# A change to a kernel

A Trainium2 kernel in raw Bass. Each change is traced through the code before it is run; then its result is given, and at the end why.

## The inputs

From the reference program:

~~~python
kernel_name = 'mk_adaln_d1_jaxref_r8_8ffec9'
~~~

The reference program's inputs, by name, type and shape:

~~~text
L0_attn_hidden_states: float32 [2, 512, 256]
L0_attn_Wq: float32 [2048, 256]
L0_attn_Wk: float32 [512, 256]
L0_attn_Wv: float32 [512, 256]
L0_attn_Wo: float32 [256, 2048]
L0_ffn_gate_w: float32 [8, 256]
L0_ffn_w1: float32 [704, 256]
L0_ffn_w3: float32 [704, 256]
L0_ffn_w2: float32 [256, 704]
L0_ffn_a1: float32 [8, 16, 256]
L0_ffn_b1: float32 [8, 704, 16]
L0_ffn_a3: float32 [8, 16, 256]
L0_ffn_b3: float32 [8, 704, 16]
L0_ffn_a2: float32 [8, 16, 704]
L0_ffn_b2: float32 [8, 256, 16]
L0_c: float32 [2, 256]
L0_wmod: float32 [256, 1536]
~~~

## The kernel

This version passes the check below. Parts that the changes do not touch are left out, as marked.

~~~python
from contextlib import ExitStack
import numpy as np
import concourse.bass as bass
from concourse import mybir
F32 = mybir.dt.float32
F16 = mybir.dt.float16
I32 = mybir.dt.int32
ALU = mybir.AluOpType
ACT = mybir.ActivationFunctionType
AX = mybir.AxisListType
P = 128
B, S, D = 2, 512, 256
H, KVH, HD = 32, 8, 64
HW = HD // 2
F, E, R = 704, 8, 16
T = S // P
DK = D // P
G = H // KVH
UNITS = B * KVH
HEADS = B * H
# ... lines 21 to 25 left out
LORA_SCALE = 2.0
# ... lines 27 to 33 left out
FULL = F // P
FW = (FULL + 1) * P
# ... lines 36 to 70 left out
def out_bank(n):
    return 7 if n in LATE_OUT else 5
# ... lines 73 to 76 left out
def wait(eng, sem, value):
    if value < 1:
        return
    eng.wait_ge(sem, value)
# ... lines 81 to 83 left out
def block_kernel(nc, x, chunks, cos, sin, cT, wmod, gateT, out, spill):
    ctx = ExitStack()
    with ctx:
# ... lines 87 to 90 left out
        ps = ctx.enter_context(nc.psum_tensor("ps", [P, 8, 512], F32))
        S_BANK, PT_BANK, PV_BANK, MISC_BANK = 0, 2, 5, 6
# ... lines 93 to 102 left out
        c_sb = sb("c_sb", [P, DK, B])
        c_e = sb("c_e", [P, DK, B])
# ... lines 105 to 113 left out
        fsm = sb("fsm", [P, 8, T, E])
        fs1 = sb("fs1", [P, 12, T])
# ... lines 116 to 137 left out
        oT = at_sb("oT", [P, 2, 8, S], F16)
        attention_buffers.close()
        wide = sb("wide", [P, 5, T, P])
# ... lines 141 to 179 left out
        a13_h, a13_l = (ffn_cols(t, 2 * DK * F + 2 * FW, 2 * DK * P).rearrange("p (c k f) -> p c k f", c=2, k=DK)
# ... lines 181 to 189 left out
        maskT = (maskT0, maskT1)
        tm = (tm0, tm1)
# ... lines 192 to 212 left out
        s_done, maxed, exp_done, pt_done, ph_ready, pl_ready, pv_done = (
            sem(k) for k in ("s_done", "maxed", "exp_done", "pt_done", "ph_ready", "pl_ready", "pv_done"))
        rsum_ready, normed, onh_ready, onl_ready = (sem(k) for k in ("rsum_ready", "normed", "onh_ready", "onl_ready"))
        oT_landed = [sem(f"oT_landed{i}") for i in range(8)]
        op_done, op_added = sem("op_done"), sem("op_added")
        dve_passed, sp_passed = sem("dve_passed"), sem("sp_passed")
        res_mul, res_add, r_mul, r_add = sem("res_mul"), sem("res_add"), sem("r_mul"), sem("r_add")
        fs = {k: sem("f_" + k) for k in (
            "h2", "gate_mm", "lg", "v1", "eq", "rv", "fi", "oh1", "mk2", "v2", "eq2", "rv2", "fi2", "oh2",
            "dv", "ex", "den", "w1", "w2", "wide", "dwide", "mT_mm", "mT", "t_mm", "tm", "tmh", "tml", "tmd_l", "tmd_dve",
            "h2h", "h2l", "h_mm", "silu", "p", "a", "ah", "al", "al_last", "g", "g_last", "gh", "oh_d", "m_mean", "gl", "d_mm", "z_mm", "zm", "u", "uh", "ul",
            "w2_mm", "o_mm", "og", "o")}
# ... lines 225 to 307 left out
        def _(pe):
            pe.wait_ge(c_silu, 1)
            pe.wait_ge(ld_mod, 16)
            def modulation(chs):
                for ch in chs:
                    for k in range(DK):
                        mm = pe.matmul(ps[:, PV_BANK, 2 * ch:2 * ch + 2], wm[:, ch // 4, k, ch % 4 * P:(ch % 4 + 1) * P],
# ... lines 315 to 318 left out
            def transpose_rows(k, bank, buf, done, count):
                for t in range(T):
                    if k == 0:
                        pe.wait_ge(xn_ready, count + t + 1)
                    mm = pe.transpose(ps[:, bank, t * P:(t + 1) * P], buf[:, t, k * P:(k + 1) * P], ident[:, :])
# ... lines 324 to 326 left out
            def mm3(o, lh, ll, rh, rl, first, last):
                pe.matmul(o, lh, rh, start=first, stop=False)
                pe.matmul(o, lh, rl, start=False, stop=False)
                return pe.matmul(o, ll, rh, start=False, stop=last)
            def project(step):
# ... lines 332 to 351 left out
                if kind == "v":
                    t = 2 * part + s
                    c = slice(t * P, (t + 1) * P)
                    for k in range(DK):
                        w = slice(k * 256, (k + 1) * 256)
                        mm = mm3(ps[:, bank, s * 256:(s + 1) * 256], hT_h[:, b, k, c], hT_l[:, b, k, c],
                                 w_h[:, ch, w], w_l[:, ch, w], k == 0, k == DK - 1)
                else:
                    w = slice(s * 256 + part * P, s * 256 + (part + 1) * P)
                    mm = mm3(ps[:, bank, :], w_h[:, ch, w], w_l[:, ch, w], hT_h[:, b, s, :], hT_l[:, b, s, :],
# ... lines 362 to 364 left out
            def scores(m, f):
# ... lines 366 to 374 left out
                wait(pe, maxed, 3 * m + f - 1)
                off = 0
                for qt in FILLS[f]:
# ... lines 378 to 381 left out
                    mm = pe.matmul(ps[:, bank, off:off + w], qT[:, q_slot(u, j), c], kT_l[:, sg % 2, kv, 0:w],
                                   start=False, stop=True)
                    off += w
                mm.then_inc(s_done, 1)
            def transpose_probs(m):
                wait(pe, pl_ready, 2 * m - 1)
                if m == 0:
                    pe.wait_ge(hh_ready, 2 * DK)
                for i, qt in enumerate((3, 2, 0, 1)):
                    if i == 1:
                        wait(pe, pl_ready, 2 * m)
                    pe.wait_ge(exp_done, 4 * m + i + 1)
                    for kt in range(qt + 1):
                        c = ROW_OFF[qt] + kt * P
                        mm = pe.transpose(ps[:, PT_BANK + c // 512, c % 512:c % 512 + P], prob[:, m % 2, c:c + P], ident[:, :])
                    if i in (0, 3):
                        mm.then_inc(pt_done, 1)
            def values(m):
                u = m // G
                sg, kv = u // 4, u % 4
                pe.wait_ge(pl_ready, 2 * m + 2)
                pe.wait_ge(vl_ready, 4 // 2 * (sg + 1))
                wait(pe, normed, m)
                if m in (3, 5):
                    pe.wait_ge(g_ready, m // 2)
                if m > 10 and out_bank(m - 1) == PV_BANK:
                    pe.wait_ge(op_added, (m - 9) // 2)
                for qt in range(T):
                    at = qt * (HD + 1)
                    for kt in range(qt + 1):
                        c = ROW_OFF[qt] + kt * P
                        first, last = kt == 0, kt == qt
                        pe.matmul(ps[:, PV_BANK, at:at + HD + 1], ph[:, m % 2, c:c + P], vh[:, sg % 2, kt, kv, :],
                                  start=first, stop=False)
                        pe.matmul(ps[:, PV_BANK, at:at + HD], ph[:, m % 2, c:c + P], vl[:, sg % 2, kt, kv, :],
                                  start=False, stop=False)
                        mm = pe.matmul(ps[:, PV_BANK, at:at + HD + 1], pl[:, m % 2, c:c + P], vh[:, sg % 2, kt, kv, :],
                                       start=False, stop=last)
                mm.then_inc(pv_done, 1)
            def output(w, t, bank):
                b = w // 4
                if t == 0:
                    for p in range(4 * w, 4 * w + 4):
                        pe.wait_ge(oT_landed[p % 8], 32 * (p // 8 + 1))
                    pe.wait_ge(wl_ready, CHUNK_OF["o", 2 * (w % 4) + 1] + 1)
                for i in range(4):
                    p = 4 * w + i
                    ch, at = CHUNK_OF["o", p % 16 // 2], p % 2 * D
                    c = slice(t * P, (t + 1) * P)
                    mm = mm3(ps[:, bank, 0:D], oT[:, 0, p % 8, c], oT[:, 1, p % 8, c],
                             w_h[:, ch, at:at + D], w_l[:, ch, at:at + D], i == 0, i == 3)
                mm.then_inc(op_done, 1)
# ... lines 434 to 441 left out
            def gates_transposed(i, bank):
                pe.wait_ge(g_wide, i + 1)
                for c in range(2 * B):
                    mm = pe.transpose(ps[:, bank, c * P:(c + 1) * P], (gwide, gwide2)[i][:, c, :], ident[:, :])
                mm.then_inc(g_mm, 1)
            def gate_logits(b):
                pe.wait_ge(fs["h2"], 2 * (b + 1))
                if b == 0:
                    pe.wait_ge(fs["h2h"], 2)
                else:
                    pe.wait_ge(fs["h2h"], 2 * B)
                for t in range(T):
                    for k in range(DK):
# ... lines 455 to 463 stand in the diff
                    scores(n + 2, 2)
                steps = range(steps_before(n), steps_before(n + 1))
                for step in steps[:1]:
                    project(step)
                if n in (2, 4):
                    pe.wait_ge(normed, n + 1)
                    gates_transposed(n // 2 - 1, PV_BANK)
                if n == 55:
                    pe.wait_ge(raw_out, RAW_COUNT[-1])
                    transpose_rows(0, 6, xn_f[:, 0:T], xnT_mm, B * T)
                    transpose_rows(1, 7, xn_f[:, 0:T], xnT_mm, B * T)
                if n == 60:
                    pe.wait_ge(ld_ffn, 16)
# ... lines 477 to 483 stand in the diff
                        pe.wait_ge(op_added, (n - 10) // 2)
                        if n == LATE_OUT[0]:
                            pe.wait_ge(fs["h2h"], DK)
                    output((n - 10) // 8, (n - 10) % 8 // 2, out_bank(n))
                for step in steps[1:]:
                    project(step)
                if n + 3 < HEADS:
                    scores(n + 3, 1)
            def mask_transposes(b, which):
                for i in which:
                    if i < 2:
                        pe.wait_ge(fs["wide"], 2 * b + i + 1)
                    else:
                        pe.wait_ge(fs[("dwide", "w1", "w2")[i - 2]], b + 1)
                    if b == 1:
                        if i == 0:
                            pe.wait_ge(fs["p"], 2 * (FT - 2))
                        elif i == 3:
# ... lines 502 to 513 stand in the diff
                    mm.then_inc(fs["mT_mm"], 1)
            def lora_inputs(b, cs):
# ... lines 516 to 528 stand in the diff
                i = b * FT + f
                bank = 2 * (i % 2)
                if i == 0:
# ... lines 532 to 538 stand in the diff
                        pe.wait_ge(fs["mT"], 5 * B)
                if f < 2:
                    pe.wait_ge(fs["h2l"], 2 * (b + 1))
                fc = slice(f * P, (f + 1) * P)
                if f == FULL:
                    for k in range(DK):
                        mm3(ps[:, bank, :], w13e_h[:, k, :], w13e_l[:, k, :], hT_h[:, b, k, :], hT_l[:, b, k, :], k == 0, False)
                else:
                    for c in range(2):
                        for k in range(DK):
                            mm3(ps[:, bank + c, :], w13_h[:, c, k, fc], w13_l[:, c, k, fc],
                                hT_h[:, b, k, :], hT_l[:, b, k, :], k == 0, False)
            def h_lora(b, f):
                i = b * FT + f
                bank = 2 * (i % 2)
                if f == 0:
                    pe.wait_ge(fs["tmh"], (2, 7)[b])
                    pe.wait_ge(fs["tml"], 2 * b + 2)
                fc = slice(f * P, (f + 1) * P)
                for c in range(2):
                    mm = mm3(ps[:, bank + (c if f < FULL else 0), :], b13_h[:, c, fc], b13_l[:, c, fc],
                             tm_h[:, b, c, :], tm_l[:, b, c, :], False, f < FULL or c == 1)
                    mm.then_inc(fs["h_mm"], 1)
            def h_second(b, f):
# ... lines 563 to 570 left out
                for c in range(2):
                    o = ps[:, bank + (c if f < FULL else 0), :]
                    for l, r in ((b13_h, tm_h), (b13_h, tm_l), (b13_l, tm_h)):
                        mm = pe.matmul(o, l[:, c, fc], r[:, b, 2 + c, :], start=False, stop=(l is b13_l),
                                       skip_group_check=True)
                    mm.then_inc(fs["d_mm"], 1)
            def z_product(b, f):
                m, i = min(P, F - f * P), b * FT + f
                for s in range(2):
# ... lines 580 to 583 left out
                    if f == 0 and s == 0:
                        pe.wait_ge(late_l, LATE_CHUNKS)
                        pe.wait_ge(fs["mT"] if b == 0 else fs["zm"], 5 if b == 0 else 2)
                    mm = mm3(ps[:, 4 + s, :], a2_h[0:m, f, :], a2_l[0:m, f, :], av_h[0:m, i % 2, s, :], av_l[0:m, i % 2, s, :],
                             f == 0, f == FT - 1)
                    mm.then_inc(fs["z_mm"], 1)
            def w2_product(b, t, f):
# ... lines 591 to 593 left out
                for l, r in ((gsum_h, w2_h), (gsum_h, w2_l), (gsum_l, w2_h)):
                    mm = pe.matmul(ps[:, 6 + t // 2, at:at + D], l[0:m, f, c], r[0:m, f, :],
                                   start=(t % 2 == 0 and f == 0 and l is gsum_h and r is w2_h), stop=False, skip_group_check=True)
                if f == FT - 1:
                    mm.then_inc(fs["w2_mm"], 1)
# ... lines 599 to 602 left out
            def b2_product(b, t):
                at, c = t % 2 * D, slice(t * P, (t + 1) * P)
                pe.wait_ge(fs["ul"], 1 if b == 0 else 2 + t // 2)
                for l, r in ((u_h, b2_h), (u_h, b2_l), (u_l, b2_h)):
                    mm = pe.matmul(ps[:, 6 + t // 2, at:at + D], l[:, c], r, start=False, stop=(l is u_l),
# ... lines 608 to 631 stand in the diff
                        if b > 0 or f > 0:
                            h_base(b, f + 1)
                            h_lora(b, f + 1)
                        if b == 0 and f == 2:
                            pe.wait_ge(op_added, 4 * W + 4)
                            for k in range(DK):
                                transpose_rows(k, 6 + k, xn_f[:, T:2 * T], xnT_mm, (B + 1) * T)
                        if b == 0 and f == 4:
                            mask_transposes(1, (0,))
                    elif b == 0:
                        h_base(1, 0)
                        lora_inputs(1, (0,))
# ... lines 644 to 647 left out
                    if b == 0 and f == 0:
                        h_lora(0, 1)
                    if b == 0 and f == 4:
                        mask_transposes(1, (1,))
                    if b == 0 and f == 5:
                        lora_inputs(1, (1,))
                    if f > 0:
                        z_product(b, f - 1)
                    elif b > 0:
# ... lines 657 to 661 left out
                    if b == 0:
                        if f == 2:
                            gate_logits(1)
                        if f == 4:
                            pe.wait_ge(fs["lg"], 2)
                            w2_products(0, (0,))
                            mask_transposes(1, (2,))
                            w2_products(0, (1,))
                        if f == 5:
                            w2_products(0, (2,))
                            mask_transposes(1, (3,))
                            w2_products(0, (3,))
                            mask_transposes(1, (4,))
                            h_lora(1, 0)
# ... lines 676 to 685 left out
        def _(act):
            act.dma_start(c_sb[:, :, :], cT).then_inc(ld_c, 16)
# ... lines 688 to 693 left out
            act.activation(c_e[:, :, :], c_sb[:, :, :], ACT.Exp, scale=-1.0).then_inc(c_exp, 1)
# ... lines 695 to 697 left out
            def modulate(b, bank0):
                for k in range(DK):
# ... lines 700 to 702 left out
                    act.activation(hT[:, k, :], ps[:, bank0 + k, :], ACT.Identity, bias=modT[:, k, b:b + 1],
                                   scale=modT[:, 2 + k, b:b + 1]).then_inc(hT_ready, 1)
                    act.activation(hT_h[:, b, k, :], ps[:, bank0 + k, :], ACT.Identity, bias=modT[:, k, b:b + 1],
                                   scale=modT[:, 2 + k, b:b + 1]).then_inc(hh_ready, 1)
            def chunk_high(i):
                act.wait_ge(ld_w[i % WSLOTS], 16 * (i // WSLOTS + 1))
                act.activation(w_h[:, i, :], wst[:, i % WSLOTS, :], ACT.Copy).then_inc(wh_ready, 1)
            def late_high(i):
                act.wait_ge(ld_late, 16 * LATE_CHUNKS)
                act.wait_ge(proj_done, len(TILES))
                act.activation(w_h[:, i, :], late_stage(i), ACT.Copy).then_inc(late_h, 1)
            def rotated_high(it):
                rotated(act, it)
                wait(act, spilled[it % 2], 16 * (it // 2))
                act.activation(rot_h[:, it % 2, :, :], rot[:, it % 2, :, :], ACT.Copy).then_inc(rot_high, 1)
            def tile_out(i):
                kind, n, part, it = TILES[i]
                act.wait_ge(proj_done, i + 1)
                bank = {6: 0, 7: 1}.get(i, MISC_BANK + i % 2)
                if kind == "v":
                    if part == 0:
                        wait(act, pv_done, 16 * (n - 1))
                    act.activation(vh[:, n % 2, 2 * part:2 * part + 2, :, 0:HD],
                                   ps[:, bank, :].rearrange("p (t h c) -> p t h c", t=2, h=4), ACT.Copy).then_inc(vh_ready, 1)
                else:
                    if part == 0:
                        rotated(act, it - 2)
                    act.activation(raw[:, it % 2, part, :], ps[:, bank, :], ACT.Copy).then_inc(raw_out, 1)
            def exps(m, qts):
                for qt in qts:
                    act.wait_ge(maxed, 3 * m + (2, 3, 2, 1)[qt])
                    c = slice(ROW_OFF[qt], ROW_OFF[qt] + (qt + 1) * P)
                    act.activation(prob[:, m % 2, c], prob[:, m % 2, c], ACT.Exp, bias=least[:, m % 2, qt:qt + 1],
                                   scale=-1.0).then_inc(exp_done, 1)
            def probs_high(m, part):
                act.wait_ge(pt_done, 2 * m + part + 1)
                wait(act, pv_done, m - 1)
                c = PARTS[part]
                act.activation(ph[:, m % 2, c], ps[:, PT_BANK:PT_BANK + 3, :].rearrange("p a b -> p (a b)")[:, c],
                               ACT.Copy, scale=PROB_SCALE).then_inc(ph_ready, 1)
            def output_high(p):
                act.wait_ge(normed, 2 * p + 2)
                if p >= 2:
                    act.wait_ge(oT_landed[(p - 2) % 8], 32 * ((p - 2) // 8 + 1))
                act.activation(on_h[:, p % 2, :, :], on[:, p % 2, :, :], ACT.Copy).then_inc(onh_ready, 1)
# ... lines 748 to 756 left out
            act.activation(c_e[:, :, :], c_sb[:, :, :], ACT.Exp).then_inc(c_exp, 1)
            rotated_high(0)
            rotated_high(1)
            tile_out(6)
            tile_out(7)
# ... lines 762 to 767 stand in the diff
                               g_abs[:, 2 * i:2 * i + 2, :].rearrange("p k b -> p b k").unsqueeze(3).broadcast_to([P, B, 2, P]),
                               ACT.Copy).then_inc(g_wide, 1)
            def gates_out(i, bank):
                act.wait_ge(g_mm, i + 1)
                act.activation(gates[:, 2 * i:2 * i + 2, :].rearrange("p a d -> p (a d)"), ps[:, bank, :],
                               ACT.Copy).then_inc(g_ready, 1)
            def modulate_ffn(b, bank0, ks=range(DK)):
                for k in ks:
# ... lines 776 to 778 left out
                    else:
                        act.wait_ge(fs["gate_mm"], 1)
                        act.wait_ge(fs["h2l"], DK)
                    act.activation(hT[:, k, :], ps[:, bank0 + k, :], ACT.Identity, bias=modT[:, 6 + k, b:b + 1],
                                   scale=modT[:, 8 + k, b:b + 1]).then_inc(fs["h2"], 1)
                    act.activation(hT_h[:, b, k, :], ps[:, bank0 + k, :], ACT.Identity, bias=modT[:, 6 + k, b:b + 1],
                                   scale=modT[:, 8 + k, b:b + 1]).then_inc(fs["h2h"], 1)
            for n in range(FIRST_PERIOD, HEADS):
                if 0 <= n + 1 < HEADS:
# ... lines 788 to 790 left out
                if 0 <= n + 2 < HEADS:
# ... lines 792 to 803 left out
                if n in (2, 4):
                    gates_out(n // 2 - 1, PV_BANK)
# ... lines 806 to 811 left out
            def tm_high(b, which=range(4)):
                for i in which:
                    act.wait_ge(fs["tm"], 4 * b + tm_place(b, i) + 1)
                    act.activation(tm_h[:, b, i, :], tm[b][:, i, :], ACT.Copy).then_inc(fs["tmh"], 1)
            def masks_out(b, which):
                for i in which:
# ... lines 818 to 843 stand in the diff
                wait(act, fs["z_mm"], 2 * i + s - 3)
                act.activation(av_h[0:m, i % 2, s, :], av[0:m, i % 2, s, :], ACT.Copy).then_inc(fs["ah"], 1)
            def sums_high(i):
                m = min(P, F - i % FT * P)
                if i == B * FT - 1:
                    act.wait_ge(fs["g_last"], 1)
                else:
                    act.wait_ge(fs["g"], i + 1)
                if i == FT:
                    act.wait_ge(fs["w2_mm"], T)
                act.activation(gsum_h[0:m, i % FT, :], gsum[0:m, i % 2, :], ACT.Copy).then_inc(fs["gh"], 1)
            def lora_sum_high(b):
                for h in range(b + 1):
# ... lines 857 to 860 left out
                    act.activation(u_h[:, c], uT[:, 1, c], ACT.Copy).then_inc(fs["uh"], 1)
            def silu(i, s):
                bank, half = 2 * (i % 2), i % FT == FULL
                act.wait_ge(fs["h_mm"] if s == 0 else fs["d_mm"], 2 * i + 1 + half)
                wait(act, fs["p"], 2 * i + s - 1)
                if half:
# ... lines 867 to 877 stand in the diff
            for i in range(B * FT):
                products_high(i, 0)
# ... lines 880 to 886 stand in the diff
                silu(i, 1)
                if i == FT - 1:
                    tm_high(1, (1, 3))
                elif i < B * FT - 1:
# ... lines 891 to 897 stand in the diff
                if i == FT - 1:
                    masks_out(1, (3, 4))
                    sums_high(i)
                    silu(i + 1, 0)
                if i == 1:
# ... lines 903 to 909 stand in the diff
                    weights_exp(1)
                if i == FT:
                    lora_sum_high(0)
            sums_high(B * FT - 1)
            lora_sum_high(1)
        @block.vector
        def _(dve):
            dve.wait_ge(c_exp, 1)
            dve.tensor_scalar(c_e[:, :, :], c_e[:, :, :], 1.0, None, ALU.add).then_inc(c_one, 1)
            dve.wait_ge(c_one, 1)
            dve.reciprocal(c_e[:, :, :], c_e[:, :, :]).then_inc(c_rec, 1)
            dve.wait_ge(c_rec, 1)
            dve.tensor_tensor(c_s[:, :, :], c_sb[:, :, :], c_e[:, :, :], ALU.mult).then_inc(c_silu, 1)
# ... lines 923 to 933 left out
            def inverse_root(b, rnd):
# ... lines 935 to 939 left out
                dve.tensor_tensor(nrt[:, c], rstd[:, c], rstd[:, c], ALU.mult).then_inc(ln_n1, 1)
                dve.wait_ge(ln_n1, 3 * k - 2)
                dve.tensor_tensor(nrt[:, c], nrt[:, c], ve[:, c], ALU.mult).then_inc(ln_n1, 1)
                dve.wait_ge(ln_n1, 3 * k - 1)
                dve.tensor_scalar(nrt[:, c], nrt[:, c], -0.5, 1.5, ALU.mult, ALU.add).then_inc(ln_n1, 1)
                dve.wait_ge(ln_n1, 3 * k)
                dve.tensor_tensor(rstd[:, c], rstd[:, c], nrt[:, c], ALU.mult).then_inc(ln_rstd, 1)
            def normalise(b, rnd, buf, ts=range(T)):
                dve.wait_ge(ln_rstd, rnd * B + b + 1)
                for t in ts:
                    i = b * T + t
                    dve.tensor_scalar(buf[:, t, :], xs[:, i, :], mv[:, i, 0:1], rstd[:, i:i + 1],
                                      ALU.subtract, ALU.mult).then_inc(xn_ready, 1)
            def modulation_out(i, cols, c):
                dve.wait_ge(mod_mm, i + 1)
                dve.tensor_copy(modT[:, cols, :].rearrange("p c b -> p (c b)"),
                                ps[:, PV_BANK, 2 * cols.start:2 * cols.stop]).then_inc(mod_sb, 1)
# ... lines 957 to 965 left out
            for k in range(DK):
                dve.wait_ge(hh_ready, k + 1)
                dve.tensor_tensor(hT_l[:, 0, k, :], hT[:, k, :], hT_h[:, 0, k, :], ALU.subtract).then_inc(hl_first, 1)
# ... lines 969 to 972 left out
            def rope_products(it, bank0):
# ... lines 974 to 976 left out
                for o, table, done in ((rot, cos_sb, rope_dcos), (raw, sin_sb, direct_out)):
                    dve.tensor_tensor(o[:, it % 2, :, :], ps[:, bank0:bank0 + 2, :],
                                      table[:, :].unsqueeze(1).broadcast_to([P, 2, S]), ALU.mult).then_inc(done, 1)
            def rope_sums(it):
                dve.wait_ge(direct_out, it + 1)
                dve.wait_ge(rope_dcos, it + 1)
                dve.tensor_tensor(rot[:, it % 2, 0, :], rot[:, it % 2, 0, :], raw[:, it % 2, 1, :], ALU.subtract)\
# ... lines 984 to 987 left out
            def value_low(i):
                kind, n, part, it = TILES[i]
                bank = {6: 0, 7: 1}.get(i, MISC_BANK + i % 2)
                dve.wait_ge(vh_ready, VALUE_COUNT[i + 1])
                dve.tensor_tensor(vl[:, n % 2, 2 * part:2 * part + 2, :, :],
                                  ps[:, bank, :].rearrange("p (t h c) -> p t h c", t=2, h=4),
                                  vh[:, n % 2, 2 * part:2 * part + 2, :, 0:HD], ALU.subtract).then_inc(vl_ready, 1)
# ... lines 995 to 999 left out
            dve.tensor_tensor(rot_l[:, 1, :, :], rot[:, 1, :, :], rot_h[:, 1, :, :], ALU.subtract).then_inc(low_dve, 1)
# ... lines 1001 to 1007 left out
            def gate_values(i):
# ... lines 1009 to 1011 left out
                dve.tensor_scalar(gs, gsrc, 0.0, 2.0, ALU.is_ge, ALU.mult).then_inc(g_s, 1)
# ... lines 1013 to 1015 left out
                dve.tensor_tensor(gab, gs, gsrc, ALU.mult).then_inc(g_a, 1)
# ... lines 1017 to 1019 left out
                dve.tensor_tensor(gab, gab, gs, ALU.mult).then_inc(g_m, 1)
            for i in range(2):
                gate_values(i)
            def row_max(m, f):
                wait_apart(dve, s_done, 3 * m + f + 1, dve_passed)
                if f == 0:
                    wait(dve, pt_done, 2 * m - 2)
# ... lines 1027 to 1035 left out
            def probs_low(m, part):
                dve.wait_ge(ph_ready, 2 * m + part + 1)
                c = PARTS[part]
                dve.scalar_tensor_tensor(out=pl[:, m % 2, c],
                                         in0=ps[:, PT_BANK:PT_BANK + 3, :].rearrange("p a b -> p (a b)")[:, c],
                                         scalar=PROB_SCALE, in1=ph[:, m % 2, c], op0=ALU.mult, op1=ALU.subtract)\
                   .then_inc(pl_ready, 1)
            def norm(m):
                dve.wait_ge(pv_done, m + 1)
                o = ps[:, PV_BANK, 0:T * (HD + 1)].rearrange("p (t c) -> p t c", c=HD + 1)
                dve.reciprocal(rsum[:, :].unsqueeze(2), o[:, :, HD:HD + 1]).then_inc(rsum_ready, 1)
                dve.wait_ge(rsum_ready, m + 1)
                p, half = m // 2, m % 2
                wait(dve, onl_ready, p - 1)
                dve.tensor_tensor(on[:, p % 2, :, half * HD:(half + 1) * HD], o[:, :, 0:HD],
                                  rsum[:, :].unsqueeze(2).broadcast_to([P, T, HD]), ALU.mult).then_inc(normed, 1)
            def op_add(w, t, bank):
                dve.wait_ge(op_done, 4 * w + t + 1)
                if w % 4 == 0:
                    if w > 0:
                        dve.wait_ge(res_add, t + 1)
                    dve.tensor_copy(acc[:, t, :], ps[:, bank, 0:D]).then_inc(op_added, 1)
                else:
                    dve.wait_ge(op_added, 4 * w + t - 3)
                    dve.tensor_tensor(acc[:, t, :], ps[:, bank, 0:D], acc[:, t, :], ALU.add).then_inc(op_added, 1)
            for n in range(FIRST_PERIOD, HEADS):
                if 0 <= n + 2 < HEADS:
                    row_max(n + 2, 0)
                if n > 10 and n % 2 == 1:
                    op_add((n - 11) // 8, (n - 11) % 8 // 2, out_bank(n - 1))
                if 0 <= n + 2 < HEADS:
                    row_max(n + 2, 1)
                if 0 <= n + 1 < HEADS:
# ... lines 1069 to 1071 left out
                if 0 <= n + 2 < HEADS:
                    row_max(n + 2, 2)
                for i in range(8, len(TILES)):
                    if TILES[i][0] == "v" and tile_period(i) + 1 == n:
                        value_low(i)
                if n in (41, 43, 45, 47):
                    dve.wait_ge(res_add, (n - 39) // 2)
                    row_stats((n - 41) // 2)
                if n == 48:
                    row_sums(0, 1)
                if 0 <= n + 1 < HEADS:
                    probs_low(n + 1, 1)
            W = HEADS // 8 - 1
            def one(i):
                return fsm[:, i, :, :]
            def col(i):
                return fs1[:, i, :].unsqueeze(2).broadcast_to([P, T, E])
            revb = rev[:, :].unsqueeze(1).broadcast_to([P, T, E])
            def first_max(k, logits, oh, vmax, names, scratch):
                s_v, s_eq, s_rv, s_fi, s_oh = names
                dve.tensor_reduce(fs1[:, vmax, :], one(logits), AX.X, ALU.max).then_inc(fs[s_v], 1)
                dve.wait_ge(fs[s_v], k)
                dve.tensor_tensor(one(scratch), one(logits), col(vmax), ALU.is_equal).then_inc(fs[s_eq], 1)
                dve.wait_ge(fs[s_eq], k)
                dve.tensor_tensor(one(scratch + 1), one(scratch), revb, ALU.mult).then_inc(fs[s_rv], 1)
                dve.wait_ge(fs[s_rv], k)
                dve.tensor_reduce(fs1[:, vmax + 8, :], one(scratch + 1), AX.X, ALU.max).then_inc(fs[s_fi], 1)
                dve.wait_ge(fs[s_fi], k)
                dve.tensor_tensor(one(oh), one(scratch + 1), col(vmax + 8), ALU.is_equal).then_inc(fs[s_oh], 1)
                dve.wait_ge(fs[s_oh], k)
            def first_choice(b):
                k = b + 1
                dve.wait_ge(fs["gate_mm"], k)
                dve.tensor_copy(one(0).rearrange("p t e -> p (t e)"), ps[:, 6, 0:T * E]).then_inc(fs["lg"], 1)
                dve.wait_ge(fs["lg"], k)
                first_max(k, 0, 1, 0, ("v1", "eq", "rv", "fi", "oh1"), 4)
                dve.scalar_tensor_tensor(out=one(2), in0=one(1), scalar=-3.0e38, in1=one(0), op0=ALU.mult, op1=ALU.add)\
                   .then_inc(fs["mk2"], 1)
                dve.wait_ge(fs["mk2"], k)
            def second_choice(b):
# ... lines 1112 to 1125 stand in the diff
                dve.wait_ge(fs["ex"], k)
                dve.tensor_scalar(fs1[:, 5, :], fs1[:, 4, :], 1.0, None, ALU.add).then_inc(fs["den"], 1)
                dve.wait_ge(fs["den"], 3 * b + 1)
                dve.reciprocal(fs1[:, 6, :], fs1[:, 5, :]).then_inc(fs["den"], 1)
                dve.wait_ge(fs["den"], 3 * b + 2)
# ... lines 1131 to 1159 stand in the diff
                dve.wait_ge(fs["h2h"], DK + k + 1)
                dve.tensor_tensor(hT_l[:, 1, k, :], hT[:, k, :], hT_h[:, 1, k, :], ALU.subtract).then_inc(fs["h2l"], 1)
            def activation_product(b, f, s):
                m, i = min(P, F - f * P), b * FT + f
                bank, q = 2 * (i % 2), 2 * i + s
                dve.wait_ge(fs["silu"], q + 1)
                dve.wait_ge(fs["h_mm"] if s == 0 else fs["d_mm"], 2 * i + 2)
                if f == FULL:
                    dve.tensor_tensor(pr[0:m, s, :], ps[HALF:P, bank, :], sil[HALF:P, s, :], ALU.mult).then_inc(fs["p"], 1)
                else:
                    dve.tensor_tensor(pr[:, s, :], ps[:, bank + 1, :], sil[:, s, :], ALU.mult).then_inc(fs["p"], 1)
                dve.wait_ge(fs["p"], q + 1)
                wait(dve, fs["g"], i - 1)
                wait(dve, fs["al"], q - 3)
                if f == 0:
                    dve.wait_ge(fs["mT"], 5 * (b + 1))
                dve.tensor_tensor(av[0:m, i % 2, s, :], pr[0:m, s, :], maskT[b][0:m, 3 + s, :], ALU.mult).then_inc(fs["a"], 1)
            def products_low_last():
# ... lines 1178 to 1183 left out
                dve.tensor_tensor(av_l[0:m, i % 2, 1, :], av[0:m, i % 2, 1, :], av_h[0:m, i % 2, 1, :], ALU.subtract)\
                   .then_inc(fs["al_last"], 1)
            def lora_sum_low(b):
                for h in range(b + 1):
                    c = slice(h * S // 2, S if b == 0 else (h + 1) * S // 2)
                    dve.wait_ge(fs["uh"], b + h + 1)
                    dve.tensor_tensor(u_l[:, c], uT[:, 1, c], u_h[:, c], ALU.subtract).then_inc(fs["ul"], 1)
            def lora_sum(b):
# ... lines 1192 to 1194 left out
                dve.tensor_tensor(uT[:, 0, :], ps[:, 4, :], maskT[b][:, 0, :], ALU.mult).then_inc(fs["zm"], 1)
                dve.wait_ge(fs["z_mm"], 2 * FT * (b + 1))
                for h in range(b + 1):
                    c = slice(h * S // 2, S if b == 0 else (h + 1) * S // 2)
                    dve.tensor_tensor(uT[:, 1, c], ps[:, 5, c], maskT[b][:, 1, c], ALU.mult).then_inc(fs["zm"], 1)
                    dve.wait_ge(fs["zm"], 2 * b + 2 + h)
                    dve.tensor_tensor(uT[:, 1, c], uT[:, 1, c], uT[:, 0, c], ALU.add).then_inc(fs["u"], 1)
            def store_sum(b, halves=range(2)):
                gb = gates[:, B + b, :].unsqueeze(1).broadcast_to([P, 2, D])
                for i in halves:
# ... lines 1205 to 1207 left out
                    dve.tensor_tensor(y, ps[:, 6 + i, :].rearrange("p (t d) -> p t d", t=2), gb, ALU.mult).then_inc(fs["og"], 1)
                    dve.wait_ge(fs["og"], q + 1)
                    xb = xs[:, 2 * q:2 * q + 2, :]
                    dve.tensor_tensor(xb, xb, y, ALU.add).then_inc(fs["o"], 1)
            for b in range(B):
# ... lines 1213 to 1225 stand in the diff
                            mask_input(1, 0)
                            mask_input(1, 2)
                    elif f == 1:
                        lora_sum_low(0)
                    elif f in (3, 4):
                        store_sum(0, (f - 3,))
                    activation_product(b, f, 1)
                    if b == 0:
# ... lines 1234 to 1238 left out
                        if f == 5:
                            mask_input(1, 1)
                            mask_input(1, 3)
                            mask_input_low(1, 0)
                            mask_input_low(1, 1)
                    elif f == 0:
# ... lines 1245 to 1250 left out
        def _(pool):
# ... lines 1252 to 1256 left out
            for e in range(E):
                pool.memset(rev[:, e:e + 1], float(E - e)).then_inc(k_ones, 1)
            n_ones = 4 + E
# ... lines 1260 to 1267 left out
            def chunk_low(i):
                pool.wait_ge(wh_ready, i + 1)
                pool.tensor_tensor(w_l[:, i, :], wst[:, i % WSLOTS, :], w_h[:, i, :], ALU.subtract).then_inc(wl_ready, 1)
            def late_low(i):
                pool.wait_ge(late_h, i + 1)
                pool.tensor_tensor(w_l[:, i, :], late_stage(i), w_h[:, i, :], ALU.subtract).then_inc(late_l, 1)
            def rope_products(it):
                pool.wait_ge(raw_out, 2 * (it - DIRECT) + 2)
                lowered(pool, it - 2)
                for o, table, done in ((rot, cos_sb, rope_cos), (raw, sin_sb, rope_sin)):
                    pool.tensor_tensor(o[:, it % 2, :, :], raw[:, it % 2, :, :],
                                       table[:, :].unsqueeze(1).broadcast_to([P, 2, S]), ALU.mult).then_inc(done, 1)
            def rope_sums(it):
# ... lines 1281 to 1286 left out
                pool.tensor_tensor(rot[:, it % 2, 0, :], rot[:, it % 2, 0, :], raw[:, it % 2, 1, :], ALU.subtract)\
# ... lines 1288 to 1291 left out
            def rotated_low(it):
                pool.wait_ge(rot_high, it + 1)
                pool.tensor_tensor(rot_l[:, it % 2, :, :], rot[:, it % 2, :, :], rot_h[:, it % 2, :, :], ALU.subtract)\
                    .then_inc(low_pool, 1)
            def output_low(p):
                pool.wait_ge(onh_ready, p + 1)
                pool.tensor_tensor(on_l[:, p % 2, :, :], on[:, p % 2, :, :], on_h[:, p % 2, :, :], ALU.subtract)\
                    .then_inc(onl_ready, 1)
            def residual_first(t):
                pool.wait_ge(op_added, 13 + t)
                pool.wait_ge(g_ready, 1)
                pool.tensor_tensor(acc[:, t, :], acc[:, t, :], gates[:, 0, :], ALU.mult).then_inc(res_mul, 1)
                pool.wait_ge(res_mul, t + 1)
                pool.tensor_tensor(xs[:, t, :], xs[:, t, :], acc[:, t, :], ALU.add).then_inc(res_add, 1)
            def inverse_root(b):
# ... lines 1307 to 1312 left out
                for step in range(ROOT_STEPS):
                    pool.tensor_tensor(nrt[:, c], rstd[:, c], rstd[:, c], ALU.mult).then_inc(ln_n1, 1)
# ... lines 1315 to 1414 left out
def kernel(L0_attn_hidden_states, L0_attn_Wq, L0_attn_Wk, L0_attn_Wv, L0_attn_Wo, L0_ffn_gate_w, L0_ffn_w1,
# ... lines 1416 to 1434 left out
    w1, w3 = by_width(L0_ffn_w1), by_width(L0_ffn_w3)
# ... lines 1436 to 1462 left out
~~~

## The check

Each version is built for the chip and then run in the instruction-level simulator with its race detector on. The run must end, and the outputs must be finite and agree with the reference within bounds. A version can fail by a data race, a semaphore race, a deadlock, NaN or inf, wrong values, a read of memory that it has not written, or a refusal by the build. The simulator fills memory that was never written with NaN and refuses most reads of bytes that still belong to an earlier tile.

## Change 1, to the kernel above

~~~diff
--- before.py
+++ after.py
@@ -455,9 +455,15 @@
                         mm = pe.matmul(ps[:, 6, t * E:(t + 1) * E], hT[:, k, t * P:(t + 1) * P], gate_sb[:, k, :],
                                        start=(k == 0), stop=(k == DK - 1))
                 mm.then_inc(fs["gate_mm"], 1)
+            W = HEADS // 8 - 1
             for n in range(FIRST_PERIOD, HEADS):
+                if n == HEADS - 2:
+                    pe.wait_ge(op_added, (n - 10) // 2)
+                    output(W - 1, 2, out_bank(n))
                 if 0 <= n + 1 < HEADS:
                     transpose_probs(n + 1)
+                if n == HEADS - 1:
+                    output(W - 1, 3, MISC_BANK)
                 if n >= 0:
                     values(n)
                 if 0 <= n + 2 < HEADS:
@@ -477,7 +483,7 @@
                     gate_logits(0)
                 if n + 3 < HEADS:
                     scores(n + 3, 0)
-                if n >= 10 and n % 2 == 0:
+                if n >= 10 and n % 2 == 0 and n < HEADS - 2:
                     if out_bank(n) == PV_BANK:
                         pe.wait_ge(normed, n + 1)
                     else:
@@ -502,12 +508,12 @@
                             pe.wait_ge(fs["tm"], 8)
                         else:
                             pe.wait_ge(fs["mT"], 5 + i)
+                    elif i == 0:
+                        pe.wait_ge(pl_ready, 2 * HEADS)
                     elif i == 1:
-                        pe.wait_ge(op_added, 28)
-                    elif i == 2:
-                        pe.wait_ge(fs["mT"], 1)
-                    elif i > 2:
-                        pe.wait_ge(fs["tm"], i)
+                        pe.wait_ge(normed, HEADS)
+                    else:
+                        pe.wait_ge(fs["mT"], i - 1)
                     bank = 3 if b == 1 else 4 + i % 2
                     for t in range(T):
                         mm = pe.transpose(ps[:, bank, t * P:(t + 1) * P], wide[:, i, t, :], ident[:, :])
@@ -516,13 +522,13 @@
                 pe.wait_ge(fs["h2l"], 2 * (b + 1))
                 for c in cs:
                     if b == 0:
-                        pe.wait_ge(fs["mT"], 2 + c)
+                        pe.wait_ge(pl_ready, 2 * HEADS)
                     elif c == 0:
                         pe.wait_ge(fs["mT"], 8)
                     else:
                         pe.wait_ge(fs["tm"], 6)
                     for k in range(DK):
-                        mm = mm3(ps[:, 3 if b == 1 else 5 - c, :], a13_h[:, c, k, :], a13_l[:, c, k, :],
+                        mm = mm3(ps[:, 3 if b == 1 else 2 + c, :], a13_h[:, c, k, :], a13_l[:, c, k, :],
                                  hT_h[:, b, k, :], hT_l[:, b, k, :], k == 0, k == DK - 1)
                     mm.then_inc(fs["t_mm"], 1)
             def h_base(b, f):
@@ -532,7 +538,7 @@
                     pe.wait_ge(wl_ready, N_CHUNKS)
                     pe.wait_ge(maxed, 3 * HEADS)
                 elif i == 1:
-                    pe.wait_ge(pl_ready, 2 * HEADS)
+                    pe.wait_ge(fs["tm"], 4)
                 else:
                     pe.wait_ge(fs["p"], 2 * i - 2)
                     if i == FT + 1:
@@ -608,24 +614,20 @@
                                    skip_group_check=True)
                 if t % 2 == 1:
                     mm.then_inc(fs["o_mm"], 1)
-            W = HEADS // 8 - 1
-            pe.wait_ge(normed, HEADS)
+            def last_output(t):
+                wait(pe, op_added, 4 * W + t - 1)
+                output(W, t, MISC_BANK + 1 - t % 2)
+            lora_inputs(0, (0, 1))
+            mask_transposes(0, (0, 1))
             h_base(0, 0)
-            h_base(0, 1)
-            output(W - 1, 3, PV_BANK)
-            mask_transposes(0, (0, 1))
-            def last_output(t):
-                pe.wait_ge(fs["lg"], 1)
-                wait(pe, op_added, 4 * W + t - 1)
-                output(W, t, MISC_BANK + t % 2)
+            mask_transposes(0, (2,))
             last_output(0)
-            mask_transposes(0, (2,))
             last_output(1)
-            lora_inputs(0, (0, 1))
+            h_lora(0, 0)
+            mask_transposes(0, (3, 4))
             last_output(2)
             last_output(3)
-            h_lora(0, 0)
-            mask_transposes(0, (3, 4))
+            h_base(0, 1)
             for b in range(B):
                 for f in range(FT):
                     if f < FT - 1:
@@ -762,6 +764,23 @@
             chunk_high(4)
             rotated_high(2)
             modulate(1, 2)
+            def weights_exp(b):
+                act.wait_ge(fs["dv"], b + 1)
+                act.activation(fs1[:, 4, :], fs1[:, 3, :], ACT.Exp).then_inc(fs["ex"], 1)
+            def choice_wide(b, i):
+                if b > 0:
+                    act.wait_ge(fs["mT_mm"], 5)
+                act.wait_ge(fs[("oh1", "oh2", "oh_d")[i]], b + 1)
+                act.activation(wide[:, i, :, :].rearrange("p t (e r) -> p t e r", r=R),
+                               fsm[:, (1, 3, 2)[i], :, :].unsqueeze(3).broadcast_to([P, T, E, R]), ACT.Copy, scale=LORA_SCALE)\
+                   .then_inc(fs["wide" if i < 2 else "dwide"], 1)
+            def weights_wide(b):
+                if b > 0:
+                    act.wait_ge(fs["mT_mm"], 5)
+                for i, name in enumerate(("w1", "w2")):
+                    act.wait_ge(fs["den"], 3 * b + 2 + i)
+                    act.activation(wide[:, 3 + i, :, :], fs1[:, 6 + i, :].unsqueeze(2).broadcast_to([P, T, P]), ACT.Copy)\
+                       .then_inc(fs[name], 1)
             def gates_wide(i):
                 act.wait_ge(g_m, i + 1)
                 act.activation((gwide, gwide2)[i].rearrange("p (b k) d -> p b k d", b=B),
@@ -818,26 +837,10 @@
                     act.wait_ge(fs["mT_mm"], 5 * b + i + 1)
                     bank = 3 if b == 1 else 4 + i % 2
                     act.activation(maskT[b][:, i, :], ps[:, bank, :], ACT.Copy).then_inc(fs["mT"], 1)
-            def weights_exp(b):
-                act.wait_ge(fs["dv"], b + 1)
-                act.activation(fs1[:, 4, :], fs1[:, 3, :], ACT.Exp).then_inc(fs["ex"], 1)
-            def choice_wide(i):
-                act.wait_ge(fs["mT_mm"], 5)
-                act.wait_ge(fs[("oh1", "oh2", "oh_d")[i]], (2, 2, 1)[i])
-                act.activation(wide[:, i, :, :].rearrange("p t (e r) -> p t e r", r=R),
-                               fsm[:, (1, 3, 2)[i], :, :].unsqueeze(3).broadcast_to([P, T, E, R]), ACT.Copy, scale=LORA_SCALE)\
-                   .then_inc(fs["wide" if i < 2 else "dwide"], 1)
             def normalise(t):
                 act.wait_ge(fs["m_mean"], 2)
                 act.activation(xn_f[:, T + t, :], xs[:, T + t, :], ACT.Identity, bias=nrt[:, T + t:T + t + 1],
                                scale=rstd[:, T + t:T + t + 1]).then_inc(xn_ready, 1)
-            def weights_wide(b):
-                if b > 0:
-                    act.wait_ge(fs["mT_mm"], 5)
-                for i, name in enumerate(("w1", "w2")):
-                    act.wait_ge(fs["den"], 3 * b + 2 + i)
-                    act.activation(wide[:, 3 + i, :, :], fs1[:, 6 + i, :].unsqueeze(2).broadcast_to([P, T, P]), ACT.Copy)\
-                       .then_inc(fs[name], 1)
             def products_high(i, s):
                 m = min(P, F - i % FT * P)
                 act.wait_ge(fs["a"], 2 * i + s + 1)
@@ -867,11 +870,17 @@
                     act.activation(sil[HALF:P, s, :], ps[0:HALF, bank, :], ACT.Silu).then_inc(fs["silu"], 1)
                 else:
                     act.activation(sil[:, s, :], ps[:, bank, :], ACT.Silu).then_inc(fs["silu"], 1)
+            act.wait_ge(s_done, 3 * HEADS)
+            choice_wide(0, 0)
+            choice_wide(0, 1)
             weights_exp(0)
+            choice_wide(0, 2)
+            act.activation(c_e[:, :, :], c_sb[:, :, :], ACT.Silu)
+            masks_out(0, (0, 1))
             weights_wide(0)
-            masks_out(0, (0, 1, 2))
-            act.activation(c_e[:, :, :], c_sb[:, :, :], ACT.Silu)
-            tm_high(0)
+            tm_high(0, (0, 1))
+            masks_out(0, (2,))
+            tm_high(0, (2, 3))
             act.wait_ge(late_l, LATE_CHUNKS)
             silu(0, 0)
             masks_out(0, (3, 4))
@@ -880,7 +889,7 @@
                 if i == 2:
                     modulate_ffn(1, 6)
                 if i == 4:
-                    choice_wide(1)
+                    choice_wide(1, 1)
                 if i == FT - 1:
                     weights_wide(1)
                     tm_high(1, (0, 2))
@@ -891,7 +900,7 @@
                     silu(i + 1, 0)
                 if i == 4:
                     masks_out(1, (1,))
-                    choice_wide(2)
+                    choice_wide(1, 2)
                 products_high(i, 1)
                 if i > 0 and i != FT:
                     sums_high(i - 1)
@@ -903,7 +912,7 @@
                     for t in range(T):
                         normalise(t)
                 if i == 3:
-                    choice_wide(0)
+                    choice_wide(1, 0)
                     masks_out(1, (0,))
                 if i == 4:
                     masks_out(1, (2,))
@@ -1112,14 +1121,8 @@
                 k = b + 1
                 first_max(k, 2, 3, 1, ("v2", "eq2", "rv2", "fi2", "oh2"), 6)
                 dve.tensor_tensor(fs1[:, 3, :], fs1[:, 1, :], fs1[:, 0, :], ALU.subtract).then_inc(fs["dv"], 1)
-            def choices_wide():
-                for i, oh in enumerate((1, 3)):
-                    o = wide[:, i, :, :].rearrange("p t (e r) -> p t e r", r=R)
-                    dve.tensor_scalar(o, one(oh).unsqueeze(3).broadcast_to([P, T, E, R]), LORA_SCALE, None, ALU.mult)\
-                       .then_inc(fs["wide"], 1)
-                dve.wait_ge(fs["wide"], 2)
-                dve.tensor_tensor(wide[:, 2, :, :], wide[:, 1, :, :], wide[:, 0, :, :], ALU.subtract).then_inc(fs["dwide"], 1)
-            def choices_difference():
+            def choices_difference(b):
+                dve.wait_ge(fs["oh2"], b + 1)
                 dve.tensor_tensor(one(2), one(3), one(1), ALU.subtract).then_inc(fs["oh_d"], 1)
             def weights(b):
                 k = b + 1
@@ -1131,29 +1134,26 @@
                 dve.tensor_tensor(fs1[:, 7, :], fs1[:, 4, :], fs1[:, 6, :], ALU.mult).then_inc(fs["den"], 1)
             def mask_input(b, i):
                 dve.wait_ge(fs["t_mm"], 2 * b + i % 2 + 1)
-                dve.tensor_tensor(tm[b][:, i, :], ps[:, 5 - i % 2 if b == 0 else 3, :], maskT[b][:, i - i % 2, :], ALU.mult)\
+                dve.tensor_tensor(tm[b][:, i, :], ps[:, 2 + i % 2 if b == 0 else 3, :], maskT[b][:, i - i % 2, :], ALU.mult)\
                    .then_inc(fs["tm"], 1)
             def mask_input_low(b, i):
                 dve.wait_ge(fs["tmh"], 4 * b + tm_place(b, i) + 1)
                 dve.tensor_tensor(tm_l[:, b, i, :], tm[b][:, i, :], tm_h[:, b, i, :], ALU.subtract).then_inc(fs["tml"], 1)
-            def mask_inputs():
-                dve.wait_ge(fs["mT"], 3)
-                mask_input(0, 0)
-                mask_input(0, 1)
-                mask_input_low(0, 0)
-                mask_input_low(0, 1)
-                mask_input(0, 2)
-                mask_input(0, 3)
             first_choice(0)
             second_choice(0)
-            choices_wide()
-            op_add(W - 1, 3, PV_BANK)
+            choices_difference(0)
+            op_add(W - 1, 3, MISC_BANK)
             weights(0)
-            for t in range(2):
-                op_add(W, t, MISC_BANK + t % 2)
-            mask_inputs()
-            for t in range(2, T):
-                op_add(W, t, MISC_BANK + t % 2)
+            dve.wait_ge(fs["mT"], 2)
+            mask_input(0, 0)
+            mask_input(0, 1)
+            mask_input_low(0, 0)
+            mask_input_low(0, 1)
+            dve.wait_ge(fs["mT"], 3)
+            mask_input(0, 2)
+            mask_input(0, 3)
+            op_add(W, 0, MISC_BANK + 1)
+            op_add(W, 1, MISC_BANK)
             dve.wait_ge(fs["tmh"], 4)
             dve.tensor_tensor(tm_l[:, 0, 3, :], tm[0][:, 3, :], tm_h[:, 0, 3, :], ALU.subtract).then_inc(fs["tmd_dve"], 1)
             def input_low(k):
@@ -1213,13 +1213,16 @@
                 for f in range(FT):
                     activation_product(b, f, 0)
                     if b == 0:
+                        if f == 0:
+                            op_add(W, 2, MISC_BANK + 1)
+                            op_add(W, 3, MISC_BANK)
                         if f == 3:
                             first_choice(1)
                             for k in range(DK):
                                 input_low(k)
                         if f == 4:
                             second_choice(1)
-                            choices_difference()
+                            choices_difference(1)
                         if f == 5:
                             weights(1)
                             dve.wait_ge(fs["mT"], 8)
~~~

### Trace

1. The hunks, in order.
   - PE loop: defines W = 64//8 - 1 = 7. It adds `output(W - 1, 2, out_bank(n))` at n = 62 and `output(W - 1, 3, MISC_BANK)` (bank 6) at n = 63. The ordinary output now stops before n = 62.
   - `mask_transposes`: new b = 0 waits on pl_ready, normed and mT, banks 4 and 5.
   - `lora_inputs`: b = 0 moves from banks 5, 4 to banks 2, 3.
   - `h_base`: i = 1 waits on tm 4.
   - PE tail: reordered. It drops `pe.wait_ge(fs["lg"], 1)` and swaps the last outputs to banks 7, 6, 7, 6.
   - ACT: `choice_wide(b, i)`, `weights_exp` and `weights_wide` move earlier. The b = 0 masks in `wide` are now written by ACT, and tm_high and masks_out are split.
   - DVE: `choices_wide` goes, `choices_difference(b)` is used for both b, `mask_input` reads 2 + i%2, and op_add(6,3) reads bank 6. Two op_adds move into the b = 0, f = 0 trip.

2. Output at n = 62. Before, (62-10)//8 = 6 and 52%8//2 = 2, so w = 6 and t = 2 are unchanged. The wait is op_added 26, matching 26 earlier groups (0 to 25). DVE at n = 63 runs op_add(6, 2, out_bank(62)), the same bank. `LATE_OUT` is left out. If 62 is in it, the bank is 7 and group 25 has been read at op_added 26, so the bank is free. Nothing is charged here.

3. Output at n = 63. It issues after the last `transpose_probs` (m = 63 ran at n = 62) and before `values(63)`. With t = 3 the oT waits are skipped, since `if t == 0` guards them, and w = 6, t = 0 took them earlier. It writes `ps[:, bank, 0:D]`, which is bank 6, columns 0 to 255, and its first matmul has start=True.
   - What else lives in bank 6? `gate_logits(0)` writes `ps[:, 6, t * E:(t + 1) * E]`, columns 0 to 31, and the loop calls it before `scores(n + 3, 0)` and the output of its trip, under the n == 60 branch.
   - Its reader is `first_choice(0)`: `dve.tensor_copy(one(0)..., ps[:, 6, 0:T * E]).then_inc(fs["lg"], 1)`.
   - Does anything make PE wait for that copy? The old `last_output` held `pe.wait_ge(fs["lg"], 1)`. The removed lines carried it away, and the new output has no wait at all.

4. Could the copy still come first by another chain? DVE calls `first_choice(0)` after its n loop. PE's tail waits `normed` >= HEADS, so norm(63) must run, and it waits `pv_done` 64. The lines left out at 1069 to 1071 lie inside that loop. The printed call to `first_choice(0)` stands after it, with nothing printed between that touches bank 6. DVE at n = 63 also waits `op_done` 27.
   - `pv_done` 64 comes from the last matmul of `values(63)`.
   - That matmul is issued after output(6, 3, 6).
   - The Trainium skill's TensorE page says matmuls start and complete in program order.
   - So output group 27 has landed before norm(63) runs, if norm(63) precedes `first_choice(0)` in the loop. The printed code gives it no other place, because the tail after `first_choice(0)` holds no norm call.

5. What the read obtains. Columns 0 to 31 of bank 6 now hold the first 32 columns of an attention output projection partial sum in place of T*E router logits. `fs["gate_mm"]` was already 1, so the copy does not stall. PE writes bank 6 again only in `last_output(1)`, which waits op_added 28, after op_add(6,3) and so after `first_choice(0)`. The stale data is therefore the projection on every schedule.

6. Is this a data race or a wrong value? The write is ordered before the read through pv_done, and the logit write was made on the same PE queue. Both accesses are ordered, only in the wrong order. A collision needs them at once, and norm(63) stands between. No race is reported for this pair. op_add(6,3) itself still reads its correct sum.

7. Effect. `first_max` takes the maximum and one-hot of unrelated numbers. The choice picks other experts per token, and `weights` uses exp(v2 - v1) with v2 <= v1, so everything stays finite. The LoRA contributions of batch 0 then use wrong masks and weights, and `u`, `gsum` and the stored sum of batch 0 change.

8. Lora and base banks. `lora_inputs(0)` writes banks 2 and 3 after pl_ready 128. By then both PT readers are past, since probs_low waits for ph_ready. mask_input 0 to 3 read banks 2 and 3, bringing tm to 4. `h_base(0, 1)` has bank 2*(1%2) = 2 and waits tm 4. Closed.

9. Mask banks. i = 0 writes bank 4 after pl_ready 128. i = 1 writes bank 5 after normed 64. i = 2 (bank 4) waits mT 1, i = 3 (bank 5) waits mT 2, and i = 4 (bank 4) waits mT 3. Each waits for the previous ACT read of its bank. Closed.

10. Writers of `wide`. ACT increments `wide` twice and `dwide` once for b = 0. For b = 1 the waits oh1, oh2 and oh_d >= 2 match one increment per b. `choices_difference(0)` overwrites one(2) after `first_max` has read it and oh2 is 1. ACT reads it after oh_d 1. DVE's rewrite for b = 1 at f = 3 follows `silu` waits, and those come after ACT's early reads. Closed.

11. Deadlock check of the tail.
   - PE: t_mm 2 and mT_mm 2, then h_base(0,0), then i = 2 waits dwide.
   - ACT: wide, exp after dv, dwide, mT 2, w1 after den 2 and w2 after den 3.
   - DVE: oh_d, op_add(6,3) with op_done already 28, den, mT 2, tm 2, tml 2, mT 3, tm 4, then adds 28 and 29.
   - PE: last_output(0) waits op_added 27, (1) waits 28, h_lora waits tmh 2 and tml 2, (2) waits 29, (3) waits 30.
   - DVE's adds 30 and 31 follow `activation_product(0, 0, 0)`, which needs h_mm 2 and mT 5, and both were produced before last_output(2). PE then waits tm 4, already reached. No cycle.

12. Forecast. The weightiest finding is step 5: it holds on every schedule and raises no earlier error, because its accesses are ordered. No race or cycle was found elsewhere. The unseen LATE_OUT list and buffer aliasing leave some room. The run should end with finite values that disagree with the reference through the routing of batch 0.

Verdict before the run: it gives wrong values (chance of passing: 7 in 100).

### Result

The version read memory that it had not written, or went out of bounds.

~~~text
RuntimeError: Attempt to read data for sbuf tensor oT (id: 51) accessed memory that's potentially conflicting with
  - av_h (line 88, 
~~~

## Trying a fix

The message says a read of `oT` met memory that may already belong to `av_h`; it is cut after line 88 of the `av_h` entry. `output` reads `oT` on PE, and ACT writes `av_h` in `products_high`. The change put `h_lora(0, 0)` before `last_output(2)` and `last_output(3)`. Its `h_mm` releases `silu(0, 0)`, `activation_product(0, 0, 0)`, then `products_high(0, 0)`. Group 31 even waits for `op_added` 30, which now comes after that product. A repair must issue every `oT` read before `h_mm` rises; a wait on `av_h` alone would leave `sil`, `pr` and `av` open. Adds 30 and 31 must then precede the product, or PE and DVE deadlock. Step 5 also holds: the logits need copying out before group 27 takes bank 6.

~~~diff
--- before.py
+++ after.py
@@ -464,4 +464,5 @@
                     transpose_probs(n + 1)
                 if n == HEADS - 1:
+                    pe.wait_ge(fs["lg"], 1)
                     output(W - 1, 3, MISC_BANK)
                 if n >= 0:
@@ -624,8 +625,8 @@
             last_output(0)
             last_output(1)
-            h_lora(0, 0)
             mask_transposes(0, (3, 4))
             last_output(2)
             last_output(3)
+            h_lora(0, 0)
             h_base(0, 1)
             for b in range(B):
@@ -1084,4 +1085,7 @@
                     if TILES[i][0] == "v" and tile_period(i) + 1 == n:
                         value_low(i)
+                if n == HEADS - 2:
+                    dve.wait_ge(fs["gate_mm"], 1)
+                    dve.tensor_copy(fsm[:, 0, :, :].rearrange("p t e -> p (t e)"), ps[:, 6, 0:T * E]).then_inc(fs["lg"], 1)
                 if n in (41, 43, 45, 47):
                     dve.wait_ge(res_add, (n - 39) // 2)
@@ -1111,6 +1115,7 @@
             def first_choice(b):
                 k = b + 1
-                dve.wait_ge(fs["gate_mm"], k)
-                dve.tensor_copy(one(0).rearrange("p t e -> p (t e)"), ps[:, 6, 0:T * E]).then_inc(fs["lg"], 1)
+                if b > 0:
+                    dve.wait_ge(fs["gate_mm"], k)
+                    dve.tensor_copy(one(0).rearrange("p t e -> p (t e)"), ps[:, 6, 0:T * E]).then_inc(fs["lg"], 1)
                 dve.wait_ge(fs["lg"], k)
                 first_max(k, 0, 1, 0, ("v1", "eq", "rv", "fi", "oh1"), 4)
@@ -1155,4 +1160,6 @@
             op_add(W, 0, MISC_BANK + 1)
             op_add(W, 1, MISC_BANK)
+            op_add(W, 2, MISC_BANK + 1)
+            op_add(W, 3, MISC_BANK)
             dve.wait_ge(fs["tmh"], 4)
             dve.tensor_tensor(tm_l[:, 0, 3, :], tm[0][:, 3, :], tm_h[:, 0, 3, :], ALU.subtract).then_inc(fs["tmd_dve"], 1)
@@ -1214,7 +1221,4 @@
                     activation_product(b, f, 0)
                     if b == 0:
-                        if f == 0:
-                            op_add(W, 2, MISC_BANK + 1)
-                            op_add(W, 3, MISC_BANK)
                         if f == 3:
                             first_choice(1)
~~~

All `oT` reads now precede `h_lora(0, 0)` on PE, so `h_mm` orders the writes of `av_h` after them. Adds 30 and 31 wait only for output groups, and ACT reaches `silu(0, 0)` after the `tm_high` calls that PE and DVE need, so no cycle is seen. The logits are copied at n = 62, and `lg` still rises once per batch. The left-out `LATE_OUT` list and the placement of `wide` remain the main risks. Chance of passing: 79 in 100.

The patched version passed the check.

The run confirms that the patch as a whole passes; no hunk was run alone, nor the patched version on a chip. It cures the fault but adds more order than needed. The cause's "Group 31 even waits for `op_added` 30, which now comes after that product" is false: groups 0 to 27 give 28, so `op_add(W, 1, MISC_BANK)` gives 30 before the product. The deadlock claim falls too, so moving two adds was unneeded. That `sil`, `pr` and `av` lie open guesses at left-out layout. So "A repair must issue every `oT` read before `h_mm` rises" is too strict for the reported fault. The patch gives up overlapping the first `silu` with the last outputs; by the printed code, a wait on `op_done` 32 before the first `av_h` write, or moving the two adds alone, would also order that write after the reads. Moving the two adds alone was not run.

## Why change 1 failed

Two rules bear on the case. The first decides the reported failure: the simulator's refusal to read bytes that belong to another tile. Before the change, `last_output(3)` stood ahead of `h_lora(0, 0)` on PE, and DVE ran every `op_add(W, t, ...)` before `activation_product(0, 0, 0)`. Either order alone kept the first write of `av_h` behind the last read of `oT`, and the change removed both.

The second rests on the printed code: a PSUM result must be read out before a later matmul of another group writes its columns. The old `pe.wait_ge(fs["lg"], 1)` and bank 5 for group 27 kept the logits in bank 6 intact. The patched version restores that wait ahead of group 27 and moves the copy into the DVE loop, so the wait can be met.

On a chip (not run) the hazard is real: the Trainium skill's overview says engines run independently and unsynchronised access to one memory is a hazard.

The trace in hindsight. Step 11 held the evidence and missed it. It records that `h_mm` 2 and `mT` 5 "were produced before last_output(2)", but tests this only for a cycle. For `mT` 5 the record is also too strong: PE issues the transposes before `last_output(2)`, but ACT copies them out after `silu(0, 0)`, and nothing orders those copies before that output. It never asks what ACT writes next or whether `oT` is still being read. Step 12 then says "No race or cycle was found elsewhere". The printed code shows the danger: `oT` is allocated just before `attention_buffers.close()`, after which `wide` is allocated, and `products_high(0, 0)` has no wait on `op_done`.

Steps 3 to 5 name a separate fault that appears real by reading. The failing run's message does not report it, and no run showed wrong values from it. The patched version mends it along with the first fault, so its pass does not test the two apart. Step 5's claim holds for the failing code, but the forecast that the run would end with wrong values missed the error that stopped it.

To carry over. When late reads of a buffer from a closed scope move behind the work that feeds the next phase, follow that work to its first write into reused memory and look for a chain of waits and queue order that puts this write after the last old read.
